# A change to a kernel

A Trainium2 kernel in Tile. Each change is traced through the code before it is run; then its result is given, and at the end why.

## The inputs

From the reference program:

~~~python
kernel_name = 'mk_flamingo_gated_d4_seqx_r8_c030b7'
~~~

The reference program's inputs, by name, type and shape:

~~~text
x: float32 [4, 256, 256]
ctx_512: float32 [4, 256, 64]
g_xattn: float32 [4]
g_ffn: float32 [4]
L0_xattn_W_k: float32 [64, 64]
L0_xattn_b_k: float32 [64]
L0_xattn_ln_gamma: float32 [256]
L0_xattn_ln_beta: float32 [256]
L0_ffn_gate_w: float32 [256, 8]
L0_ffn_gate_b: float32 [8]
L0_ffn_expert_w: float32 [8, 256, 256]
L0_ffn_expert_b: float32 [8, 256]
L1_xattn_Wq: float32 [256, 256]
L1_xattn_Wkv_expand: float32 [512, 64]
L1_xattn_Wout: float32 [256, 256]
L1_ffn_w_gate: float32 [1024, 256]
L1_ffn_w_up: float32 [1024, 256]
L1_ffn_w_down: float32 [256, 1024]
L2_xattn_Wq: float32 [64, 64]
L2_xattn_Wk: float32 [64, 64]
L2_xattn_gamma_raw: float32 []
L2_ffn_w12: float32 [8, 256, 256]
L2_ffn_w3: float32 [8, 256, 128]
L2_ffn_router_w: float32 [8, 256]
L2_ffn_expert_bias: float32 [8]
L2_ffn_sw1: float32 [1024, 256]
L2_ffn_sw2: float32 [1024, 256]
L2_ffn_sw3: float32 [256, 1024]
L3_ffn_W_router: float32 [8, 256]
L3_ffn_W_sgate: float32 [1, 256]
L3_ffn_Ws_gate_up: float32 [256, 1408]
L3_ffn_Ws_down: float32 [704, 256]
L3_ffn_We_gate_up: float32 [8, 256, 352]
L3_ffn_We_down: float32 [8, 176, 256]
~~~

## The kernel

This version passes the check below. Parts that the changes do not touch are left out, as marked.

~~~python
from contextlib import ExitStack, contextmanager
import numpy as np
import concourse.bass as bass
import concourse.tile as tile
from concourse import mybir
from concourse._compat import with_exitstack
from concourse.masks import make_identity
F32 = mybir.dt.float32
BF16 = mybir.dt.bfloat16
U32 = mybir.dt.uint32
AF = mybir.ActivationFunctionType
ALU = mybir.AluOpType
AX = mybir.AxisListType
PSUM = bass.MemoryType.PSUM
P = 128
B, S, D, C = 4, 256, 256, 64
NT = B * S // P
HT = NT // 2
TH = HT * P
KC = D // P
E = 8
H1, D1 = 16, 16
# ... lines 23 to 25 left out
TOPK2 = int(S * 0.3)
SH2, RT2 = 1024, 128
SH3, RT3 = 704, 176
RH3 = RT3 // 2
ROUND = 12582912.0
NEG = -1.0e30
LOWEST = -3.0e38
# ... lines 33 to 35 left out
CW_Q2 = CW_V1 + H1 * (D1 + 1)
CW_K2 = CW_Q2 + C
CW_END = CW_K2 + C
CHUNKS2S = [P] * (SH2 // P)
CHUNKS2R = [RT2] * E
CHUNKS3S = [min(P, SH3 - c) for c in range(0, SH3, P)]
CHUNKS3R = [RH3] * (2 * E)
@with_exitstack
def flamingo(ctx: ExitStack, tc: tile.TileContext, a: dict, out: bass.AP):
    nc = tc.nc
    const = ctx.enter_context(tc.tile_pool(name="const", bufs=1))
    wpool = ctx.enter_context(tc.tile_pool(name="wpool", bufs=13))
    xtp = ctx.enter_context(tc.tile_pool(name="xtp", bufs=2))
    xnp = ctx.enter_context(tc.tile_pool(name="xnp", bufs=6))
    tmp = ctx.enter_context(tc.tile_pool(name="tmp", bufs=4))
    small = ctx.enter_context(tc.tile_pool(name="small", bufs=4))
    pools = {}
    @contextmanager
    def psum(stage, singles, doubles):
        with ExitStack() as both:
            for n, bufs in ((1, singles), (2, doubles)):
                if bufs:
                    pools[n] = both.enter_context(
                        tc.tile_pool(name=f"ps{n}_{stage}", bufs=bufs, space=PSUM, reuse_waits="tile")
                    )
            yield
    def bank(dtype=F32):
        return pools[1].tile([P, 512 if dtype == F32 else 1024], dtype, tag="b1", name="b1")
    def banks():
        return pools[2].tile([P, 2, 512], F32, tag="b2", name="b2")
    stage = ctx.enter_context(ExitStack())
    stage.enter_context(psum("l0", 4, 2))
    def sm(shape, name, dtype=F32):
        return small.tile([P, *shape], dtype, tag=name, name=name)
    def t512(name):
        return tmp.tile([P, 512], F32, tag="t512", name=name)
    turn = [0]
    def evac(dst, src):
        turn[0] ^= 1
        if turn[0]:
            nc.vector.tensor_copy(dst, src)
        else:
            nc.scalar.copy(dst, src)
    def weights(src, width):
        w = wpool.tile([P, 1024], F32, tag="w", name="w")
        nc.sync.dma_start(w[:, :width], src)
        return w
    x = []
    xv = a["x"].rearrange("b (t p) d -> (b t) p d", p=P)
    for t in range(NT):
        xt = const.tile([P, D], F32, tag=f"x{t}", name=f"x{t}")
        nc.sync.dma_start(xt, xv[t])
        x.append(xt)
    ctxA = const.tile([C + 1, B * S], F32, tag="ctxA", name="ctxA")
    nc.sync.dma_start(ctxA, a["ctxA"])
    cw = const.tile([C + 1, CW_END], F32, tag="cw", name="cw")
    nc.sync.dma_start(cw, a["cw"])
    gates = const.tile([P, 2, 4], F32, tag="gates", name="gates")
    nc.sync.dma_start(gates[:, 0, :], a["g_xattn"].partition_broadcast(P))
    nc.sync.dma_start(gates[:, 1, :], a["g_ffn"].partition_broadcast(P))
    rows = const.tile([P, 2, D], F32, tag="rows", name="rows")
    nc.sync.dma_start(rows[:, 0, :], a["ln_gamma"].partition_broadcast(P))
    nc.sync.dma_start(rows[:, 1, :], a["ln_beta"].partition_broadcast(P))
    router = const.tile([P, KC, 3 * E + 1], F32, tag="router", name="router")
    nc.sync.dma_start(router, a["router"])
    rbias = const.tile([P, 2, E], F32, tag="rbias", name="rbias")
    nc.sync.dma_start(rbias[:, 0, :], a["gate_b"].partition_broadcast(P))
    nc.sync.dma_start(rbias[:, 1, :], a["expert_bias"].partition_broadcast(P))
    gam = const.tile([P, 1], F32, tag="gam", name="gam")
    nc.sync.dma_start(gam, a["gamma_raw"].partition_broadcast(P))
    had = const.tile([P, P], F32, tag="had", name="had")
    nc.sync.dma_start(had, a["hadamard"])
    ident = const.tile([P, P], F32, tag="ident", name="ident")
    make_identity(nc, ident)
    identb = const.tile([P, P], BF16, tag="identb", name="identb")
    nc.vector.tensor_copy(identb, ident)
    ones = const.tile([P, P], F32, tag="ones", name="ones")
    nc.gpsimd.memset(ones, 1.0)
    neghalf = const.tile([P, HT], F32, tag="neghalf", name="neghalf")
    nc.gpsimd.memset(neghalf, -0.5)
    iota = const.tile([P, E], F32, tag="iota", name="iota")
    nc.gpsimd.iota(iota, [[1, E]], base=0, channel_multiplier=0, allow_small_or_imprecise_dtypes=True)
    cmask = const.tile([P, 2, 3, P], BF16, tag="cmask", name="cmask")
    nc.gpsimd.memset(cmask, 0.0)
    for side, sign in ((0, -1), (1, 1)):
        for blk in (0, 2):
            nc.gpsimd.affine_select(
                out=cmask[:, side, blk, :], in_=cmask[:, side, blk, :], pattern=[[sign, P]],
                compare_op=ALU.is_ge, fill=NEG, base=0, channel_multiplier=-sign,
            )
    nc.scalar.activation(gates, gates, AF.Tanh)
    def gate(kind, layer):
        return gates[:, kind, layer : layer + 1]
    def layernorm(h):
        mv = sm([HT, 2], "ln_mv")
        for i in range(HT):
            st = sm([6], "ln_st")
            nc.vector.bn_stats(st, x[h * HT + i])
            nc.vector.bn_aggr(mv[:, i, :], st)
        ve = sm([HT], "ln_ve")
        nc.vector.tensor_scalar_add(ve, mv[:, :, 1], 1e-5)
        rstd = sm([HT], "ln_rstd")
        nc.gpsimd.tensor_tensor(rstd, ve, neghalf, ALU.pow)
        tiles = []
        for i in range(HT):
            xn = xnp.tile([P, D], F32, tag="xn", name="xn")
            nc.vector.tensor_scalar(
                xn, x[h * HT + i], mv[:, i, 0:1], rstd[:, i : i + 1], ALU.subtract, ALU.mult
            )
            tiles.append(xn)
        return tiles
    def transposed(tiles):
        xt = xtp.tile([P, KC, TH], F32, tag="xnT", name="xnT")
        for kc in range(KC):
            pt = bank()
            for i, xn in enumerate(tiles):
                nc.tensor.transpose(pt[:, i * P : (i + 1) * P], xn[:, kc * P : (kc + 1) * P], ident)
            evac(xt[:, kc, :], pt)
        return xt
    def project(dst, lhs, rhs):
        for kc in range(KC):
            nc.tensor.matmul(dst, lhs(kc), rhs(kc), start=kc == 0, stop=kc == KC - 1)
    def route(xt, c0, n):
        pl = bank()[:, : HT * n].rearrange("p (t e) -> p t e", e=n)
        for i in range(HT):
            project(
                pl[:, i, :], lambda kc: xt[:, kc, i * P : (i + 1) * P], lambda kc: router[:, kc, c0 : c0 + n]
            )
        return pl
    def top2(vals):
        m8 = sm([HT, E], "top_m8")
        i8 = sm([HT, E], "top_i8", U32)
        for i in range(HT):
            nc.vector.max(out=m8[:, i, :], in_=vals[:, i, :])
            nc.vector.max_index(out=i8[:, i, :], in_max=m8[:, i, :], in_values=vals[:, i, :])
        at = sm([HT, 2], "top_at")
        nc.vector.tensor_copy(at, i8[:, :, 0:2])
        mask = sm([HT, E], "top_mask")
        other = sm([HT, E], "top_other")
        io = iota.unsqueeze(1).to_broadcast([P, HT, E])
        nc.vector.tensor_tensor(mask, io, at[:, :, 0:1].to_broadcast([P, HT, E]), ALU.is_equal)
        nc.vector.tensor_tensor(other, io, at[:, :, 1:2].to_broadcast([P, HT, E]), ALU.is_equal)
        nc.vector.tensor_add(mask, mask, other)
        return mask
    def add_scaled(t, val, scale):
        nc.vector.scalar_tensor_tensor(x[t], val, scale, x[t], ALU.mult, ALU.add)
    def swiglu(dst, w, hs, xt):
        pg = banks()
        for side in range(2):
            project(
                pg[:hs, side, :],
                lambda kc: w[:, (side * KC + kc) * hs : (side * KC + kc + 1) * hs],
                lambda kc: xt[:, kc, :],
            )
        sil = t512("sil")
        nc.scalar.activation(sil[:hs, :], pg[:hs, 0, :], AF.Silu)
        nc.vector.tensor_mul(dst, pg[:hs, 1, :], sil[:hs, :])
    def swiglu_ffn(pool, xts, name, shared, routed, per_expert, shared_scale, combine):
        ws = [(weights(a[name + "_s"][j, :, : 4 * hs + D], 4 * hs + D), hs) for j, hs in enumerate(shared)]
        for h in range(2):
            hT = pool.tile([P, len(shared), TH], F32, tag="hT", name="hT")
            for j, (w, hs) in enumerate(ws):
                swiglu(hT[:hs, j, :], w, hs, xts[h])
            for i in range(HT):
                po = bank()[:, :D]
                for j, (w, hs) in enumerate(ws):
                    nc.tensor.matmul(
                        po, hT[:hs, j, i * P : (i + 1) * P], w[:hs, 4 * hs : 4 * hs + D],
                        start=j == 0, stop=j == len(ws) - 1,
                    )
                add_scaled(h * HT + i, po, shared_scale(h, i))
        for e in range(E):
            js = range(e * per_expert, (e + 1) * per_expert)
            ws = [(weights(a[name + "_r"][j, :, : 4 * routed[j] + D], 4 * routed[j] + D), routed[j]) for j in js]
            for h in range(2):
                he = pool.tile([P, per_expert, TH], F32, tag="he", name="he", bufs=3)
                for j, (w, hs) in enumerate(ws):
                    swiglu(he[:hs, j, :], w, hs, xts[h])
                for i in range(HT):
                    po = bank()[:, :D]
                    for j, (w, hs) in enumerate(ws):
                        nc.tensor.matmul(
                            po, he[:hs, j, i * P : (i + 1) * P], w[:hs, 4 * hs : 4 * hs + D],
                            start=j == 0, stop=j == len(ws) - 1,
                        )
                    add_scaled(h * HT + i, po, combine(h, i, e))
    with tc.tile_pool(name="l0a", bufs=1) as lp:
        kvT = lp.tile([C, B * S], F32, tag="kvT", name="kvT")
        for h in range(2):
            pk = bank()
            nc.tensor.matmul(
                pk[:C, :], cw[:, CW_KV0 : CW_KV0 + C], ctxA[:, h * TH : (h + 1) * TH], start=True, stop=True
            )
            evac(kvT[:, h * TH : (h + 1) * TH], pk[:C, :])
        kvn = lp.tile([P, NT, C], F32, tag="kvn", name="kvn")
        pk = bank()
        for t in range(NT):
            nc.tensor.matmul(
                pk[:, t * C : (t + 1) * C], ctxA[:, t * P : (t + 1) * P], cw[:, CW_KV0 : CW_KV0 + C],
                start=True, stop=True,
            )
        evac(kvn.rearrange("p t c -> p (t c)"), pk)
        for h in range(2):
            xt = transposed(layernorm(h))
            sim = lp.tile([P, HT, S], F32, tag="sim", name="sim", bufs=2)
            mv = sm([HT, 2], "s0_mv")
            for b in range(2):
                bb = 2 * h + b
                po = bank()
                for jc in range(2):
                    nc.tensor.matmul(
                        po[:C, :S], kvn[:, 2 * bb + jc, :], xt[:, jc, b * S : (b + 1) * S],
                        start=jc == 0, stop=jc == 1,
                    )
                oT = t512("oT0")[:C, :S]
                evac(oT, po[:C, :S])
                for it in range(2):
                    i = 2 * b + it
                    ps = bank()[:, :S]
                    nc.tensor.matmul(
                        ps, oT[:, it * P : (it + 1) * P], kvT[:, bb * S : (bb + 1) * S], start=True, stop=True
                    )
                    st = sm([6], "ln_st")
# ... lines 259 to 284 left out
    graph = const.tile([P, NT, S], F32, tag="graph", name="graph")
    def graph_rows(pool, qkT2, t, rows_of):
# ... lines 287 to 291 left out
        sim = pool.tile([P, S], F32, tag="g_sim", name="g_sim")
        sig = pool.tile([P, S], F32, tag="g_sig", name="g_sig")
        nc.vector.tensor_copy(sim, ps)
        nc.scalar.activation(sig, ps, AF.Sigmoid, scale=1.0 / 16.0)
        left = sim
        for k in range(0, TOPK2, 8):
            m8 = sm([8], "g_m8")
            nc.vector.max(out=m8, in_=left)
            if k + 8 < TOPK2:
                work = pool.tile([P, S], F32, tag="g_work", name="g_work")
# ... lines 302 to 307 left out
    def graph_batch(b, al):
        for it in range(2):
            pt = bank()[:, :S]
            for jt in range(2):
                nc.tensor.transpose(pt[:, jt * P : (jt + 1) * P], al[:, jt, it * P : (it + 1) * P], ident)
            nc.vector.tensor_add(graph[:, 2 * b + it, :], al[:, it, :], pt)
    with tc.tile_pool(name="l0f", bufs=2) as lp:
        eb = lp.tile([P, E * D], F32, tag="eb", name="eb", bufs=1)
        nc.sync.dma_start(eb, a["expert_b"].partition_broadcast(P))
        qkT2 = lp.tile([C, 2, B * S], F32, tag="qkT2", name="qkT2", bufs=1)
        for side, c0 in enumerate((CW_Q2, CW_K2)):
# ... lines 319 to 322 left out
        ws = [weights(a["expert_w"][j], KC * 2 * D) for j in range(E // 2)]
        for h in range(2):
# ... lines 325 to 330 left out
            for i in range(HT):
                t = h * HT + i
                re = lp.tile([P, E, D], F32, tag="re", name="re")
# ... lines 334 to 348 left out
                if t % 2 == 0:
                    al = lp.tile([P, 2, S], F32, tag="al", name="al")
# ... lines 351 to 353 left out
    with tc.tile_pool(name="l1", bufs=1) as l1:
        wq1 = [l1.tile([P, 2 * FF1], BF16, tag=f"wq1_{n}", name=f"wq1_{n}") for n in range(3)]
        mw = l1.tile([P, 3], F32, tag="mw", name="mw")
        rmw = l1.tile([P, 3], F32, tag="rmw", name="rmw")
# ... lines 358 to 381 left out
        with tc.tile_pool(name="l1a", bufs=2) as lp, psum("l1a", 8, 0):
            wq = weights(a["l1_wq"], KC * 4 * P)
            wo = weights(a["l1_wo"], KC * D)
            kT = lp.tile([P, 4, B * S], F32, tag="kT1", name="kT1", bufs=1)
# ... lines 386 to 394 left out
            va = lp.tile([P, NT, H1, 32], F32, tag="va1", name="va1", bufs=1)
# ... lines 396 to 403 left out
            for n in range(2):
                cm = lp.tile([P, 2, 4, 4, 32], F32, tag=f"cm1_{n}", name=f"cm1_{n}", bufs=1)
                nc.gpsimd.memset(cm, 0.0)
                cms.append(cm)
            ternary()
            def group(n):
                return slice(32 * n, 32 * (n + 1))
            def masked(side):
                pn = [bank() for _ in range(4)]
                for n in range(4):
                    nc.tensor.matmul(
                        pn[n][:, : 3 * P].rearrange("p (a k) -> p a k", a=3)[:, 0::2, :], identb,
                        cmask[:, side, 0::2, :], start=True, stop=False,
                    )
                return pn
            def maxima(b):
                tok = slice((b % 2) * S, (b % 2 + 1) * S)
                qT = lp.tile([P, 4, S], F32, tag="qT1", name="qT1")
# ... lines 422 to 427 left out
                m3 = lp.tile([P, 4, 4, 3], F32, tag="m31", name="m31")
# ... lines 429 to 459 left out
            def attended(b, qT):
                att = [lp.tile([P, H1, D1], F32, tag=f"att1_{qt}", name=f"att1_{qt}") for qt in range(2)]
                for j in range(4):
# ... lines 463 to 473 left out
                    pT = lp.tile([P, 4, 3 * P], F32, tag="pT1", name="pT1", bufs=3)
# ... lines 475 to 491 left out
                    oT = lp.tile([P, 2, S], F32, tag="oT1", name="oT1")
# ... lines 493 to 506 left out
                for qt in range(2):
# ... lines 508 to 511 left out
                    attT = lp.tile([P, D], F32, tag="attT1", name="attT1")
# ... lines 513 to 530 left out
        with tc.tile_pool(name="l1f", bufs=2) as lp:
            gdn = l1.tile([P, 1], F32, tag="gdn", name="gdn")
            nc.vector.tensor_scalar(gdn, mw[:, 2:3], gate(1, 1), 1.0 / 128.0, ALU.mult, ALU.mult)
            def rounded(dst, src, scale, work):
                nc.vector.tensor_scalar(work, src, scale, ROUND, ALU.mult, ALU.add)
                nc.vector.tensor_scalar(dst, work, ROUND, 127.0, ALU.subtract, ALU.min)
            for h in range(2):
# ... lines 538 to 551 left out
                for i in range(HT):
                    q = lp.tile([P, D], BF16, tag="xq", name="xq", bufs=4)
# ... lines 554 to 560 left out
                xqT = lp.tile([P, KC, TH], BF16, tag="xqT", name="xqT")
# ... lines 562 to 566 left out
                z = lp.tile([P, FF1 // P, TH], F32, tag="z", name="z", bufs=3)
# ... lines 568 to 579 left out
                for s in (1, 2, 4):
                    zn = lp.tile([P, FF1 // P, TH], F32, tag="z", name="z", bufs=3)
# ... lines 582 to 588 left out
                for i in range(HT):
# ... lines 590 to 601 left out
                    work = lp.tile([P, FF1], F32, tag="hwork", name="hwork")
                    hq = lp.tile([P, FF1], BF16, tag="hq", name="hq")
                    rounded(hq, pf.rearrange("p a c -> p (a c)"), hs, work)
                    pt = bank(BF16)
                    for c in range(FF1 // P):
                        nc.tensor.transpose(pt[:, c * P : (c + 1) * P], hq[:, c * P : (c + 1) * P], identb)
                    hqT = lp.tile([P, FF1], BF16, tag="hqT", name="hqT")
                    evac(hqT, pt)
                    po = bank()[:, :D]
                    for c in range(FF1 // P):
                        nc.tensor.matmul(
                            po, hqT[:, c * P : (c + 1) * P], wq1[2][:, c * D : (c + 1) * D],
                            start=c == 0, stop=c == FF1 // P - 1,
                        )
                    coef = sm([1], "q_coef")
                    nc.vector.tensor_mul(coef, hm, gdn)
                    add_scaled(h * HT + i, po, coef)
    nc.scalar.activation(gam, gam, AF.Sigmoid)
    cg = const.tile([P, 2], F32, tag="cg", name="cg")
    nc.vector.tensor_scalar(cg[:, 1:2], gam, gate(0, 2), 0.5, ALU.mult, ALU.mult)
    nc.vector.tensor_scalar(cg[:, 0:1], gam, -1.0, 1.0, ALU.mult, ALU.add)
    nc.vector.tensor_mul(cg[:, 0:1], cg[:, 0:1], gate(0, 2))
    for h in range(2):
        for i, xn in enumerate(layernorm(h)):
            t = h * HT + i
            add_scaled(t, xn, cg[:, 0:1])
            add_scaled(t, graph[:, t, :], cg[:, 1:2])
    with tc.tile_pool(name="l2f", bufs=2) as lp:
        xts, combine = [], []
        for h in range(2):
            xts.append(transposed(layernorm(h)))
            sc = sm([HT, E], "r_sc")
            nc.scalar.activation(sc, route(xts[h], E, E), AF.Sigmoid)
            sel = sm([HT, E], "r_lg")
            nc.vector.tensor_add(sel, sc, rbias[:, 1:2, :].to_broadcast([P, HT, E]))
            cwt = sm([HT, E], "r_cw")
            nc.vector.tensor_mul(cwt, top2(sel), sc)
            den = sm([HT], "r_den")
            nc.vector.tensor_reduce(den, cwt, AX.X, ALU.add)
            nc.vector.tensor_scalar_add(den, den, 1e-9)
            nc.vector.reciprocal(den, den)
            nc.vector.tensor_scalar_mul(den, den, gate(1, 2))
            nc.vector.tensor_mul(cwt, cwt, den.unsqueeze(2).to_broadcast([P, HT, E]))
            combine.append(cwt)
        swiglu_ffn(
            lp, xts, "ffn2", CHUNKS2S, CHUNKS2R, 1,
            lambda h, i: gate(1, 2), lambda h, i, e: combine[h][:, i, e : e + 1],
        )
    stage.close()
    with tc.tile_pool(name="l3a", bufs=2) as lp, psum("l3a", 8, 0):
        kT = lp.tile([P, 2, B * S], F32, tag="kT3", name="kT3", bufs=1)
        nc.sync.dma_start(kT, a["l3_kT"])
        va = lp.tile([P, NT, KV3, 32], F32, tag="va3", name="va3", bufs=1)
        nc.sync.dma_start(va, a["l3_v"])
        pads = []
        for n in range(4):
            pad = lp.tile([P, 2, G3, 4, 32], F32, tag=f"pad3_{n}", name=f"pad3_{n}", bufs=1)
            nc.gpsimd.memset(pad, 0.0)
            pads.append(pad)
        def queries(qT, ah, qt, pad):
            pt = bank()
            for g in range(G3):
                nc.tensor.transpose(
                    pt[:, g * P : (g + 1) * P], pad[:, ah, g].rearrange("p k c -> p (k c)"), ident
                )
            evac(qT[:, ah, :, qt * P : (qt + 1) * P], pt.rearrange("p (g q) -> p g q", g=G3))
        def group(k):
            return slice(32 * k, 32 * (k + 1))
        class Maxima:
            def __init__(self, b):
                self.b = b
                self.units = [(ah, qt, g0) for ah in range(2) for qt in range(2) for g0 in (0, 2)]
                self.qT = lp.tile([P, 2, G3, S], F32, tag="qT3", name="qT3")
                self.qm = lp.tile([P, 2, G3, S], F32, tag="qm3", name="qm3")
                self.pads = pads[2 * (b % 2) : 2 * (b % 2) + 2]
                for qt, pad in enumerate(self.pads):
                    if b > 1:
                        nc.gpsimd.memset(pad[:, :, :, :, D3], 0.0)
                    for ah in range(2):
                        src = tiles[2 * (b % 2) + qt].rearrange("p (a k g d) -> p a g k d", a=2, k=4, g=G3)
                        nc.gpsimd.tensor_copy(pad[:, ah, :, :, :D3], src[:, ah])
                    for ah in range(2):
                        queries(self.qT, ah, qt, pad)
            def score(self, u, k, pn, half):
                ah, qt, g0 = self.units[u]
                nc.tensor.matmul(
                    pn[:, half * S : (half + 1) * S], self.qT[group(k), ah, g0 + half, qt * P : (qt + 1) * P],
                    kT[group(k), ah, self.b * S : (self.b + 1) * S], start=True, stop=True,
                )
            def reduce(self, u, k, pn):
                ah, qt, g0 = self.units[u]
                nc.vector.tensor_reduce(
                    self.pads[qt][:, ah, g0 : g0 + 2, k, D3], pn.rearrange("p (g s) -> p g s", g=2),
                    AX.X, ALU.max, negate=True,
                )
            def finish(self, u):
                ah, qt, g0 = self.units[u]
                if g0:
                    queries(self.qm, ah, qt, self.pads[qt])
        class Sums:
            def __init__(self, b, qm):
                self.b, self.qm = b, qm
                self.units = [(ah, g0, kt) for ah in range(2) for g0 in (0, 2) for kt in range(2)]
                self.att = [lp.tile([P, H3, D3], F32, tag=f"att3_{qt}", name=f"att3_{qt}") for qt in range(2)]
                self.pT = {}
            def score(self, u, k, pn):
                ah, g0, kt = self.units[u]
                c = self.b * S + kt * P
                nc.tensor.matmul(
                    pn, kT[group(k), ah, c : c + P], self.qm[group(k), ah, g0 : g0 + 2, :], start=True, stop=True
                )
            def reduce(self, u, k, pn):
                if u not in self.pT:
                    self.pT[u] = lp.tile([P, 4, 2 * S], F32, tag="pT3", name="pT3", bufs=3)
                nc.scalar.activation(self.pT[u][:, k, :], pn, AF.Exp, scale=D3**-0.5)
            def finish(self, u):
# ... lines 718 to 728 left out
                oT = lp.tile([P, 2, S], F32, tag="oT3", name="oT3")
# ... lines 730 to 739 left out
                for qt in range(2):
                    to = self.att[qt].rearrange("p (a k g) d -> p a k g d", a=2, k=4)[:, ah, :, g0 : g0 + 2, :]
                    nc.vector.tensor_mul(to, ov[:, qt, :, :, :D3], rec[:, qt].to_broadcast([P, 4, 2, D3]))
                if u == len(self.units) - 1:
                    for qt in range(2):
                        xt = x[2 * self.b + qt]
                        nc.gpsimd.tensor_add(xt, xt, self.att[qt].rearrange("p h d -> p (h d)"))
        def matmul_set(m, mk, s, sk, u):
            ms, ss = {k: bank() for k in mk}, {k: bank() for k in sk}
            for k in mk:
                m.score(u, k, ms[k], 0)
            for k in sk:
                s.score(u, k, ss[k])
            for k in mk:
                m.score(u, k, ms[k], 1)
            for k in mk:
                m.reduce(u, k, ms[k])
            for k in sk:
                s.reduce(u, k, ss[k])
        sums = None
        for b in range(B + 1):
            if b < B and b % 2 == 0:
                tiles = layernorm(b // 2)
            mx = Maxima(b) if b < B else None
            for u in range(8):
                if mx is None or sums is None:
                    matmul_set(mx, range(4) if mx else (), sums, range(4) if sums else (), u)
                    if sums and u:
# ... lines 768 to 774 left out
                    mx.finish(u)
            if sums:
                sums.finish(7)
            sums = Sums(b, mx.qm) if mx else None
    stage.enter_context(psum("l3f", 4, 2))
    with tc.tile_pool(name="l3f", bufs=2) as lp:
        xts, combine, sgate = [], [], []
        for h in range(2):
            xts.append(transposed(layernorm(h)))
            pl = route(xts[h], 2 * E, E + 1)
            nmax = sm([HT], "r_max")
            nc.vector.tensor_reduce(nmax, pl[:, :, :E], AX.X, ALU.max, negate=True)
            pr = sm([HT, E], "r_lg")
            nc.vector.tensor_tensor(pr, pl[:, :, :E], nmax.unsqueeze(2).to_broadcast([P, HT, E]), ALU.add)
            sg = sm([HT], "r_sg")
            nc.scalar.activation(sg, pl[:, :, E], AF.Sigmoid)
            nc.vector.tensor_scalar_mul(sg, sg, gate(1, 3))
            nc.scalar.activation(pr, pr, AF.Exp)
            den = sm([HT], "r_den")
            nc.vector.tensor_reduce(den, pr, AX.X, ALU.add)
            nc.vector.reciprocal(den, den)
            nc.vector.tensor_mul(pr, pr, den.unsqueeze(2).to_broadcast([P, HT, E]))
            cwt = sm([HT, E], "r_cw")
            nc.vector.tensor_mul(cwt, top2(pr), pr)
            nc.vector.tensor_scalar_mul(cwt, cwt, gate(1, 3))
            combine.append(cwt)
            sgate.append(sg)
        swiglu_ffn(
            lp, xts, "ffn3", CHUNKS3S, CHUNKS3R, 2,
            lambda h, i: sgate[h][:, i : i + 1], lambda h, i, e: combine[h][:, i, e : e + 1],
        )
    for t in range(NT):
        nc.sync.dma_start(out[t // 2, (t % 2) * P : (t % 2 + 1) * P, :], x[t])
def _kc(w):
    n = w.shape[1]
    return w.reshape(KC, P, n).transpose(1, 0, 2).reshape(P, KC * n)
def _chunks(up_gate, down, sizes):
    gate, up = up_gate
    out = np.zeros((len(sizes), P, 4 * max(sizes) + D), np.float32)
    c = 0
    for j, hs in enumerate(sizes):
        out[j, :, : 2 * hs] = _kc(gate[:, c : c + hs])
        out[j, :, 2 * hs : 4 * hs] = _kc(up[:, c : c + hs])
        out[j, :hs, 4 * hs : 4 * hs + D] = down[c : c + hs]
        c += hs
    return out
def _layout(i):
    ctx = i["ctx_512"].reshape(B * S, C)
    one = np.ones((1, B * S), np.float32)
    cw = np.zeros((C + 1, CW_END), np.float32)
    cw[:C, CW_KV0 : CW_KV0 + C] = i["L0_xattn_W_k"].T
    cw[C, CW_KV0 : CW_KV0 + C] = i["L0_xattn_b_k"]
    wkv, wq = i["L1_xattn_Wkv_expand"], i["L1_xattn_Wq"]
    wq1 = np.zeros((D, 4 * P), np.float32)
    for h in range(H1):
        rows = slice(h * D1, (h + 1) * D1)
        k0 = 32 * h
        cw[:C, CW_K1 + k0 : CW_K1 + k0 + D1] = wkv[rows].T
        cw[C, CW_K1 + k0 + D1] = 1.0
        v0 = CW_V1 + h * (D1 + 1)
        cw[:C, v0 : v0 + D1] = wkv[D + h * D1 : D + (h + 1) * D1].T
        cw[C, v0 + D1] = 1.0
        wq1[:, k0 : k0 + D1] = wq[rows].T
    cw[:C, CW_Q2 : CW_Q2 + C] = i["L2_xattn_Wq"].T
    cw[:C, CW_K2 : CW_K2 + C] = i["L2_xattn_Wk"].T
    router = np.concatenate(
        [i["L0_ffn_gate_w"], i["L2_ffn_router_w"].T, i["L3_ffn_W_router"].T, i["L3_ffn_W_sgate"].T], axis=1
    )
    had = np.ones((1, 1), np.float32)
    while had.shape[0] < P:
        had = np.block([[had, had], [had, -had]])
    kT = np.zeros((2, 4, 32, B * S), np.float32)
    kT[:, :, :D3] = ctx.T.reshape(2, 4, D3, B * S)
    kT[:, :, D3] = 1.0
    va = np.zeros((B * S, KV3, 32), np.float32)
    va[:, :, :D3] = ctx.reshape(B * S, KV3, D3)
    va[:, :, D3] = 1.0
    w12, w3 = i["L2_ffn_w12"], i["L2_ffn_w3"]
    gu, dn = i["L3_ffn_We_gate_up"], i["L3_ffn_We_down"]
    sgu = i["L3_ffn_Ws_gate_up"]
    ew = i["L0_ffn_expert_w"].reshape(E // 2, 2, KC, P, D).transpose(0, 3, 2, 1, 4)
    a = {
        "x": i["x"],
        "ctxA": np.concatenate([ctx.T, one]),
        "cw": cw,
        "g_xattn": i["g_xattn"],
        "g_ffn": i["g_ffn"],
        "ln_gamma": i["L0_xattn_ln_gamma"],
        "ln_beta": i["L0_xattn_ln_beta"],
        "router": router.reshape(KC, P, -1).transpose(1, 0, 2),
        "gate_b": i["L0_ffn_gate_b"],
        "expert_bias": i["L2_ffn_expert_bias"],
        "gamma_raw": i["L2_xattn_gamma_raw"].reshape(1),
        "hadamard": had,
        "expert_w": ew.reshape(E // 2, P, KC * 2 * D),
        "expert_b": i["L0_ffn_expert_b"].reshape(E * D),
        "l1_wq": _kc(wq1),
        "l1_wo": _kc(i["L1_xattn_Wout"].T),
        "l1_w0": i["L1_ffn_w_gate"].T.reshape(KC, P, FF1),
        "l1_w1": i["L1_ffn_w_up"].T.reshape(KC, P, FF1),
        "l1_w2": i["L1_ffn_w_down"].T.reshape(2, 4, P, D).transpose(0, 2, 1, 3).reshape(2, P, FF1),
        "l3_kT": kT.reshape(2, P, B * S).transpose(1, 0, 2),
        "l3_v": va.reshape(NT, P, KV3, 32).transpose(1, 0, 2, 3),
        "ffn2_s": _chunks((i["L2_ffn_sw1"].T, i["L2_ffn_sw2"].T), i["L2_ffn_sw3"].T, CHUNKS2S),
        "ffn2_r": np.concatenate(
            [_chunks((w12[e, :RT2].T, w12[e, RT2:].T), w3[e].T, [RT2]) for e in range(E)]
        ),
        "ffn3_s": _chunks((sgu[:, :SH3], sgu[:, SH3:]), i["L3_ffn_Ws_down"], CHUNKS3S),
        "ffn3_r": np.concatenate(
            [_chunks((gu[e, :, :RT3], gu[e, :, RT3:]), dn[e], [RH3] * 2) for e in range(E)]
        ),
    }
    return {n: np.ascontiguousarray(v) for n, v in a.items()}
def kernel(**inputs):
    import concourse.bacc as bacc
    from concourse.bass_utils import run_bass_kernel_spmd
    arrays = _layout({n: np.asarray(v) for n, v in inputs.items()})
    nc = bacc.Bacc("TRN2", target_bir_lowering=False, num_devices=1)
    args = {
        n: nc.dram_tensor(f"in_{n}_dram", v.shape, mybir.dt.from_np(v.dtype), kind="ExternalInput").ap()
        for n, v in arrays.items()
    }
    out = nc.dram_tensor("out_dram", (B, S, D), F32, kind="ExternalOutput").ap()
    with tile.TileContext(nc) as tc:
        flamingo(tc, args, out)
    r = run_bass_kernel_spmd(nc, [{f"in_{n}_dram": v for n, v in arrays.items()}], core_ids=[0])
    return r.results[0]["out_dram"]
~~~

## The check

Each version is built for the chip and then run in the instruction-level simulator with its race detector on. The run must end, and the outputs must be finite and agree with the reference within bounds. A version can fail by a data race, a semaphore race, a deadlock, NaN or inf, wrong values, a read of memory that it has not written, or a refusal by the build. The simulator fills memory that was never written with NaN and refuses most reads of bytes that still belong to an earlier tile. Tile gives a tile its slot at its first write; tiles of one tag take their slots in the order in which the code first writes them, while other ready work may be reordered; a deadlock over slots is found when the kernel is built. The race detector takes semaphore waits and drains, with what follows from them, as order. Queue order serves between TensorE's matmuls and transposes, except in the row-tile case below; on another engine it does not order a compute instruction's write after an earlier compute instruction's read, whatever the distance. It also counts as data races, when nothing orders them, two engines on one PSUM bank and 32-partition quadrant, reads included; two matmuls from different row tiles of one tiling mode into one bank and quadrant; and two Pool instructions in which different Q7 cores both read or both write the same 16 partitions, the cores being counted from each operand's start partition. A wait on an engine's compute instruction covers its earlier compute instructions. Most reads of SBUF or PSUM bytes last written under another tensor's name are refused, padding included.

## Change 1, to the kernel above

~~~diff
--- before.py
+++ after.py
@@ -39,14 +39,15 @@
 CHUNKS2S = [P] * (SH2 // P)
 CHUNKS2R = [RT2] * E
 CHUNKS3S = [min(P, SH3 - c) for c in range(0, SH3, P)]
-CHUNKS3R = [RH3] * (2 * E)
+NB = (2 * B * S + E * (P - 1)) // P
+W3R = KC * 2 * RT3 + 2 * D
 @with_exitstack
 def flamingo(ctx: ExitStack, tc: tile.TileContext, a: dict, out: bass.AP):
     nc = tc.nc
     const = ctx.enter_context(tc.tile_pool(name="const", bufs=1))
-    wpool = ctx.enter_context(tc.tile_pool(name="wpool", bufs=13))
+    wpool = ctx.enter_context(tc.tile_pool(name="wpool", bufs=11))
     xtp = ctx.enter_context(tc.tile_pool(name="xtp", bufs=2))
-    xnp = ctx.enter_context(tc.tile_pool(name="xnp", bufs=6))
+    xnp = ctx.enter_context(tc.tile_pool(name="xnp", bufs=10))
     tmp = ctx.enter_context(tc.tile_pool(name="tmp", bufs=4))
     small = ctx.enter_context(tc.tile_pool(name="small", bufs=4))
     pools = {}
@@ -124,6 +125,29 @@
                 compare_op=ALU.is_ge, fill=NEG, base=0, channel_multiplier=-sign,
             )
     nc.scalar.activation(gates, gates, AF.Tanh)
+    rows_in = tc.dram_tile([NB * P, D], F32, name="rows_in")
+    rows_out = tc.dram_tile([NB * P, D], F32, name="rows_out")
+    zero = const.tile([P, D], F32, tag="zero", name="zero")
+    nc.gpsimd.memset(zero, 0.0)
+    nc.sync.dma_start(
+        rows_in.rearrange("(n p) d -> p n d", p=P), zero.unsqueeze(1).to_broadcast([P, NB, D])
+    )
+    onesb = const.tile([P, P], BF16, tag="onesb", name="onesb")
+    nc.gpsimd.memset(onesb, 1.0)
+    before = const.tile([P, P], BF16, tag="before", name="before")
+    nc.gpsimd.affine_select(
+        out=before, in_=onesb, pattern=[[1, P]], compare_op=ALU.is_ge, fill=0.0, base=-1, channel_multiplier=-1
+    )
+    lower = const.tile([P, E, E], F32, tag="lower", name="lower")
+    nc.gpsimd.memset(lower, 1.0)
+    nc.gpsimd.affine_select(
+        out=lower, in_=lower, pattern=[[1, E], [-1, E]], compare_op=ALU.is_ge, fill=0.0, base=-1,
+        channel_multiplier=0,
+    )
+    block = const.tile([P, NB], F32, tag="block", name="block")
+    nc.gpsimd.iota(block, [[1, NB]], base=0, channel_multiplier=0, allow_small_or_imprecise_dtypes=True)
+    part = const.tile([P, 1], F32, tag="part", name="part")
+    nc.gpsimd.iota(part, [[1, 1]], base=0, channel_multiplier=1, allow_small_or_imprecise_dtypes=True)
     def gate(kind, layer):
         return gates[:, kind, layer : layer + 1]
     def layernorm(h):
@@ -162,7 +186,7 @@
                 pl[:, i, :], lambda kc: xt[:, kc, i * P : (i + 1) * P], lambda kc: router[:, kc, c0 : c0 + n]
             )
         return pl
-    def top2(vals):
+    def top2(vals, hot=None):
         m8 = sm([HT, E], "top_m8")
         i8 = sm([HT, E], "top_i8", U32)
         for i in range(HT):
@@ -170,13 +194,96 @@
             nc.vector.max_index(out=i8[:, i, :], in_max=m8[:, i, :], in_values=vals[:, i, :])
         at = sm([HT, 2], "top_at")
         nc.vector.tensor_copy(at, i8[:, :, 0:2])
+        if hot is None:
+            hot = sm([2, HT, E], "top_hot")
+        io = iota.unsqueeze(1).to_broadcast([P, HT, E])
+        for n in range(2):
+            nc.vector.tensor_tensor(hot[:, n], io, at[:, :, n : n + 1].to_broadcast([P, HT, E]), ALU.is_equal)
         mask = sm([HT, E], "top_mask")
-        other = sm([HT, E], "top_other")
-        io = iota.unsqueeze(1).to_broadcast([P, HT, E])
-        nc.vector.tensor_tensor(mask, io, at[:, :, 0:1].to_broadcast([P, HT, E]), ALU.is_equal)
-        nc.vector.tensor_tensor(other, io, at[:, :, 1:2].to_broadcast([P, HT, E]), ALU.is_equal)
-        nc.vector.tensor_add(mask, mask, other)
+        nc.vector.tensor_add(mask, hot[:, 0], hot[:, 1])
         return mask
+    class Dispatch:
+        def __init__(self, name, pool, hot, combine):
+            self.name, self.pool = name, pool
+            mask = self.sm([NT + 1, E], "d_mask", BF16)
+            nc.gpsimd.memset(mask[:, NT, :], 0.0)
+            nc.vector.tensor_add(mask[:, :NT, :], hot[:, 0], hot[:, 1])
+            pr = bank()[:, : (NT + 1) * E].rearrange("p (t e) -> p t e", e=E)
+            nc.tensor.matmul(pr, before, mask, start=True, stop=False)
+            for t in range(NT):
+                nc.tensor.matmul(
+                    pr[:, t + 1 :, :], onesb, mask[:, t : t + 1, :].to_broadcast([P, NT - t, E]),
+                    start=False, stop=t == NT - 1, skip_group_check=True,
+                )
+            nb = self.sm([E], "d_nb")
+            nc.vector.tensor_scalar(nb, pr[:, NT, :], 1.0 / P, 0.5 - 0.5 / P, ALU.mult, ALU.add)
+            nc.vector.tensor_scalar_add(nb, nb, ROUND)
+            nc.vector.tensor_scalar(nb, nb, ROUND, None, ALU.subtract)
+            before_e = self.sm([E, E], "d_before")
+            nc.vector.tensor_mul(before_e, lower, nb.unsqueeze(1).to_broadcast([P, E, E]))
+            first = self.sm([E], "d_first")
+            nc.vector.tensor_reduce(first, before_e, AX.X, ALU.add)
+            end = self.sm([E], "d_end")
+            nc.vector.tensor_add(end, first, nb)
+            nc.vector.tensor_scalar_mul(first, first, float(P))
+            place = self.sm([NT, E], "d_place")
+            nc.vector.tensor_tensor(place, pr[:, :NT, :], first.unsqueeze(1).to_broadcast([P, NT, E]), ALU.add)
+            pick = self.sm([2, NT, E], "d_pick")
+            nc.vector.tensor_mul(pick, hot, place.unsqueeze(1).to_broadcast([P, 2, NT, E]))
+            at = self.sm([2, NT], "d_at")
+            nc.vector.tensor_reduce(at, pick, AX.X, ALU.add)
+            self.at = self.sm([2, NT], "d_row", U32)
+            nc.vector.tensor_copy(self.at, at)
+            ended = self.sm([NB, E], "d_ended")
+            nc.vector.tensor_tensor(
+                ended, block.unsqueeze(2).to_broadcast([P, NB, E]), end.unsqueeze(1).to_broadcast([P, NB, E]),
+                ALU.is_ge,
+            )
+            of = self.sm([NB], "d_of")
+            nc.vector.tensor_reduce(of, ended, AX.X, ALU.add)
+            nc.vector.tensor_scalar(of, of, float(E - 1), float(P), ALU.min, ALU.mult)
+            self.of = self.sm([NB], "d_of", U32)
+            nc.vector.tensor_scalar(self.of, of, part, None, ALU.add)
+            nc.vector.tensor_mul(pick, hot, combine.unsqueeze(1).to_broadcast([P, 2, NT, E]))
+            self.coef = self.sm([2, NT], "d_coef")
+            nc.vector.tensor_reduce(self.coef, pick, AX.X, ALU.add)
+        def sm(self, shape, name, dtype=F32):
+            return self.pool.tile([P, *shape], dtype, tag=name, name=name, bufs=1)
+        def indices(self, ap):
+            return bass.IndirectOffsetOnAxis(ap=ap, axis=0)
+        def send(self, tiles):
+            for t, xn in enumerate(tiles):
+                for n in range(2):
+                    sent = nc.gpsimd.indirect_dma_start(
+                        out=rows_in, out_offset=self.indices(self.at[:, n, t : t + 1]), in_=xn, in_offset=None
+                    )
+                    if t + n:
+                        tc.declare_no_dep(sent.ins, group=self.name, reason="all pairs have rows of their own")
+                    tc.add_to_no_dep_group(self.name, sent.ins)
+        def blocks(self, src, width):
+            for n in range(NB):
+                w = self.pool.tile([P, width], F32, tag="d_w", name="d_w", bufs=4)
+                nc.gpsimd.indirect_dma_start(
+                    out=w, out_offset=None, in_=src, in_offset=self.indices(self.of[:, n : n + 1])
+                )
+                xb = self.pool.tile([P, D], F32, tag="d_x", name="d_x", bufs=6)
+                nc.sync.dma_start(xb, rows_in[n * P : (n + 1) * P, :])
+                pt = bank()[:, :D]
+                for kc in range(KC):
+                    nc.tensor.transpose(pt[:, kc * P : (kc + 1) * P], xb[:, kc * P : (kc + 1) * P], ident)
+                xbT = self.pool.tile([P, KC, P], F32, tag="d_xT", name="d_xT", bufs=3)
+                evac(xbT.rearrange("p k t -> p (k t)"), pt)
+                yield n, xbT, w
+        def receive(self, n, y):
+            nc.sync.dma_start(rows_out[n * P : (n + 1) * P, :], y)
+        def collect(self):
+            for t in range(NT):
+                for n in range(2):
+                    y = self.pool.tile([P, D], F32, tag="d_yt", name="d_yt", bufs=8)
+                    nc.gpsimd.indirect_dma_start(
+                        out=y, out_offset=None, in_=rows_out, in_offset=self.indices(self.at[:, n, t : t + 1])
+                    )
+                    add_scaled(t, y, self.coef[:, n, t : t + 1])
     def add_scaled(t, val, scale):
         nc.vector.scalar_tensor_tensor(x[t], val, scale, x[t], ALU.mult, ALU.add)
     def swiglu(dst, w, hs, xt):
@@ -190,34 +297,31 @@
         sil = t512("sil")
         nc.scalar.activation(sil[:hs, :], pg[:hs, 0, :], AF.Silu)
         nc.vector.tensor_mul(dst, pg[:hs, 1, :], sil[:hs, :])
-    def swiglu_ffn(pool, xts, name, shared, routed, per_expert, shared_scale, combine):
-        ws = [(weights(a[name + "_s"][j, :, : 4 * hs + D], 4 * hs + D), hs) for j, hs in enumerate(shared)]
-        for h in range(2):
-            hT = pool.tile([P, len(shared), TH], F32, tag="hT", name="hT")
+    def shared_weights(name, sizes):
+        return [(weights(a[name + "_s"][j, :, : 4 * hs + D], 4 * hs + D), hs) for j, hs in enumerate(sizes)]
+    def shared_ffn(pool, ws, h, xt, scale):
+        hT = pool.tile([P, len(ws), TH], F32, tag="hT", name="hT")
+        for j, (w, hs) in enumerate(ws):
+            swiglu(hT[:hs, j, :], w, hs, xt)
+        for i in range(HT):
+            po = bank()[:, :D]
             for j, (w, hs) in enumerate(ws):
-                swiglu(hT[:hs, j, :], w, hs, xts[h])
-            for i in range(HT):
-                po = bank()[:, :D]
-                for j, (w, hs) in enumerate(ws):
-                    nc.tensor.matmul(
-                        po, hT[:hs, j, i * P : (i + 1) * P], w[:hs, 4 * hs : 4 * hs + D],
-                        start=j == 0, stop=j == len(ws) - 1,
-                    )
-                add_scaled(h * HT + i, po, shared_scale(h, i))
+                nc.tensor.matmul(
+                    po, hT[:hs, j, i * P : (i + 1) * P], w[:hs, 4 * hs : 4 * hs + D],
+                    start=j == 0, stop=j == len(ws) - 1,
+                )
+            add_scaled(h * HT + i, po, scale(i))
+    def routed_ffn(pool, xts, name, routed, combine):
         for e in range(E):
-            js = range(e * per_expert, (e + 1) * per_expert)
-            ws = [(weights(a[name + "_r"][j, :, : 4 * routed[j] + D], 4 * routed[j] + D), routed[j]) for j in js]
+            w, hs = weights(a[name + "_r"][e, :, : 4 * routed + D], 4 * routed + D), routed
             for h in range(2):
-                he = pool.tile([P, per_expert, TH], F32, tag="he", name="he", bufs=3)
-                for j, (w, hs) in enumerate(ws):
-                    swiglu(he[:hs, j, :], w, hs, xts[h])
+                he = pool.tile([P, TH], F32, tag="he", name="he", bufs=3)
+                swiglu(he[:hs, :], w, hs, xts[h])
                 for i in range(HT):
                     po = bank()[:, :D]
-                    for j, (w, hs) in enumerate(ws):
-                        nc.tensor.matmul(
-                            po, he[:hs, j, i * P : (i + 1) * P], w[:hs, 4 * hs : 4 * hs + D],
-                            start=j == 0, stop=j == len(ws) - 1,
-                        )
+                    nc.tensor.matmul(
+                        po, he[:hs, i * P : (i + 1) * P], w[:hs, 4 * hs : 4 * hs + D], start=True, stop=True
+                    )
                     add_scaled(h * HT + i, po, combine(h, i, e))
     with tc.tile_pool(name="l0a", bufs=1) as lp:
         kvT = lp.tile([C, B * S], F32, tag="kvT", name="kvT")
@@ -643,10 +747,10 @@
             nc.vector.tensor_scalar_mul(den, den, gate(1, 2))
             nc.vector.tensor_mul(cwt, cwt, den.unsqueeze(2).to_broadcast([P, HT, E]))
             combine.append(cwt)
-        swiglu_ffn(
-            lp, xts, "ffn2", CHUNKS2S, CHUNKS2R, 1,
-            lambda h, i: gate(1, 2), lambda h, i, e: combine[h][:, i, e : e + 1],
-        )
+        ws = shared_weights("ffn2", CHUNKS2S)
+        for h in range(2):
+            shared_ffn(lp, ws, h, xts[h], lambda i: gate(1, 2))
+        routed_ffn(lp, xts, "ffn2", RT2, lambda h, i, e: combine[h][:, i, e : e + 1])
     stage.close()
     with tc.tile_pool(name="l3a", bufs=2) as lp, psum("l3a", 8, 0):
         kT = lp.tile([P, 2, B * S], F32, tag="kT3", name="kT3", bufs=1)
@@ -778,9 +882,15 @@
             sums = Sums(b, mx.qm) if mx else None
     stage.enter_context(psum("l3f", 4, 2))
     with tc.tile_pool(name="l3f", bufs=2) as lp:
-        xts, combine, sgate = [], [], []
+        ws = shared_weights("ffn3", CHUNKS3S)
+        xns, xts, sgate = [], [], []
+        hot = lp.tile([P, 2, NT, E], F32, tag="hot", name="hot", bufs=1)
+        combine = lp.tile([P, NT, E], F32, tag="combine", name="combine", bufs=1)
         for h in range(2):
-            xts.append(transposed(layernorm(h)))
+            half = slice(h * HT, (h + 1) * HT)
+            tiles = layernorm(h)
+            xns += tiles
+            xts.append(transposed(tiles))
             pl = route(xts[h], 2 * E, E + 1)
             nmax = sm([HT], "r_max")
             nc.vector.tensor_reduce(nmax, pl[:, :, :E], AX.X, ALU.max, negate=True)
@@ -794,15 +904,32 @@
             nc.vector.tensor_reduce(den, pr, AX.X, ALU.add)
             nc.vector.reciprocal(den, den)
             nc.vector.tensor_mul(pr, pr, den.unsqueeze(2).to_broadcast([P, HT, E]))
-            cwt = sm([HT, E], "r_cw")
-            nc.vector.tensor_mul(cwt, top2(pr), pr)
-            nc.vector.tensor_scalar_mul(cwt, cwt, gate(1, 3))
-            combine.append(cwt)
+            top2(pr, hot[:, :, half])
+            nc.vector.tensor_scalar_mul(combine[:, half], pr, gate(1, 3))
             sgate.append(sg)
-        swiglu_ffn(
-            lp, xts, "ffn3", CHUNKS3S, CHUNKS3R, 2,
-            lambda h, i: sgate[h][:, i : i + 1], lambda h, i, e: combine[h][:, i, e : e + 1],
-        )
+        disp = Dispatch("ffn3", lp, hot, combine)
+        disp.send(xns)
+        shared_ffn(lp, ws, 0, xts[0], lambda i: sgate[0][:, i : i + 1])
+        for n, xbT, w in disp.blocks(a["ffn3_r"], W3R):
+            pg = bank()[:, : 2 * RT3]
+            project(pg, lambda kc: xbT[:, kc, :], lambda kc: w[:, kc * 2 * RT3 : (kc + 1) * 2 * RT3])
+            hb = lp.tile([P, RT3], F32, tag="hb", name="hb")
+            nc.scalar.activation(hb, pg[:, :RT3], AF.Silu)
+            nc.vector.tensor_mul(hb, hb, pg[:, RT3:])
+            pt = bank()[:, : 2 * P]
+            for c in range(2):
+                nc.tensor.transpose(pt[:RH3, c * P : (c + 1) * P], hb[:, c * RH3 : (c + 1) * RH3], ident)
+            hbT = lp.tile([P, 2, P], F32, tag="hbT", name="hbT")
+            evac(hbT[:RH3].rearrange("p c t -> p (c t)"), pt[:RH3, :])
+            po = bank()[:, :D]
+            for c in range(2):
+                c0 = KC * 2 * RT3 + c * D
+                nc.tensor.matmul(po, hbT[:RH3, c, :], w[:RH3, c0 : c0 + D], start=c == 0, stop=c == 1)
+            y = lp.tile([P, D], F32, tag="yb", name="yb", bufs=3)
+            evac(y, po)
+            disp.receive(n, y)
+        shared_ffn(lp, ws, 1, xts[1], lambda i: sgate[1][:, i : i + 1])
+        disp.collect()
     for t in range(NT):
         nc.sync.dma_start(out[t // 2, (t % 2) * P : (t % 2 + 1) * P, :], x[t])
 def _kc(w):
@@ -818,6 +945,12 @@
         out[j, :hs, 4 * hs : 4 * hs + D] = down[c : c + hs]
         c += hs
     return out
+def _blocks(up, down):
+    n = up.shape[2]
+    out = np.zeros((E, P, KC * n + down.shape[1] * D), np.float32)
+    out[:, :, : KC * n] = up.reshape(E, KC, P, n).transpose(0, 2, 1, 3).reshape(E, P, KC * n)
+    out[:, : down.shape[2], KC * n :] = down.transpose(0, 2, 1, 3).reshape(E, down.shape[2], -1)
+    return out.reshape(E * P, -1)
 def _layout(i):
     ctx = i["ctx_512"].reshape(B * S, C)
     one = np.ones((1, B * S), np.float32)
@@ -880,9 +1013,7 @@
             [_chunks((w12[e, :RT2].T, w12[e, RT2:].T), w3[e].T, [RT2]) for e in range(E)]
         ),
         "ffn3_s": _chunks((sgu[:, :SH3], sgu[:, SH3:]), i["L3_ffn_Ws_down"], CHUNKS3S),
-        "ffn3_r": np.concatenate(
-            [_chunks((gu[e, :, :RT3], gu[e, :, RT3:]), dn[e], [RH3] * 2) for e in range(E)]
-        ),
+        "ffn3_r": _blocks(gu, dn.reshape(E, 2, RH3, D)),
     }
     return {n: np.ascontiguousarray(v) for n, v in a.items()}
 def kernel(**inputs):
~~~

### Trace

1. The hunks in order.
 - Constants: `CHUNKS3R` goes; `NB` and `W3R` arrive; `wpool` drops from 13 to 11 slots and `xnp` rises from 6 to 10.
 - Setup: DRAM tiles `rows_in` and `rows_out`; const tiles `zero`, `onesb`, `before`, `lower`, `block`, `part`.
 - `top2`: optional `hot` of shape [P, 2, HT, E].
 - `Dispatch`: routing arithmetic in the `l3f` pool, every `sm` tile with `bufs=1`; then `send`, `blocks`, `receive`, `collect`.
 - `swiglu_ffn` splits into `shared_weights`, `shared_ffn` and `routed_ffn`.
 - Layer 2 call: the same work in the same order.
 - Layer 3: `hot` and `combine` tiles, then dispatch around the two halves of the shared part.
 - Host: `_blocks` lays out `ffn3_r`.

2. Constants. `NB` = (2·1024 + 8·127)//128 = 3064//128 = 23. With 2048 pairs over 8 experts, the sum of ceil(c/128) is at most floor(3064/128) = 23, so no row passes 2943. `W3R` = 2·2·176 + 512 = 1216 floats. `_blocks` gives KC·n = 2·352 = 704, plus 2·256, which is 1216 columns and E·P = 1024 rows. The two agree.

3. Weight slots. Layer 2 takes 8 shared chunks and then one per expert, against 11 slots. Layer 3 takes 6 (704 = 5·128 + 64). The shared chunks are loaded before use and no later weight is requested before they can drain. Eleven suffice. `xnp` must hold the 8 tiles in `xns` until `send`; 10 slots hold them.

4. Setup tiles. `before` keeps ones where −1 + i − k ≥ 0, so before[k, i] = 1 for k < i: a strict prefix through `lhsT.T @ rhs`. `lower` keeps e − e' − 1 ≥ 0, so e' < e. `onesb` is written by a memset before `affine_select` reads it. `zero` is set before the DMA that fills all 23·128 rows of `rows_in`, so padding rows are zero and not unwritten.

5. `top2`. In layer 2, `hot` is a small tile and both planes are written in `for n in range(2)` before the add. In layer 3, `hot[:, :, half]` selects token tiles 0–3, then 4–7; both halves are complete before `Dispatch`. `iota` covers 8 columns. The planes agree with the old mask.

6. Prefix counts in PSUM. `pr` is 72 columns of one bank. The first matmul, `start=True`, covers all 72 and sets their bits. At t=0 the ones matmul adds into tiles 1–8, at t=3 into 4–8, at t=7 into tile 8 only. All are on TensorE at full 128 rows, so one row tile. By the Trainium skill's page on PSUM, a matmul without `first_mm` adds where the bit is set. The mask's ninth plane is zeroed by `nc.gpsimd.memset(mask[:, NT, :], 0.0)`, so `pr[:, NT, :]` is the total count. Only tile 8 is covered by the matmul with `stop`; `skip_group_check=True` stands on it, and the Trainium skill says `last_mm` has no effect on hardware.

7. Rounding. Count 128k gives k + 0.496 and rounds to k; count 128k + 1 gives k + 0.504 and rounds to k + 1. Zero gives zero. So `nb` is the ceiling. `first` is the exclusive sum, scaled by 128 only after `end` is formed. `place` = rank + 128·first. `d_at` (F32) and `d_row` (U32) have different tags, so the conversion `nc.vector.tensor_copy(self.at, at)` crosses two slots.

8. Tags of the `sm` tiles in `Dispatch`, one by one: `d_mask`, `d_nb`, `d_before`, `d_first`, `d_end`, `d_place`, `d_pick`, `d_at`, `d_row`, `d_ended`, `d_of`, `d_of`, `d_coef`. `d_pick` is one tile, rewritten under the same handle after its reduction, an ordinary write after a read. `d_of`, however, is requested twice: `of = self.sm([NB], "d_of")` and `self.of = self.sm([NB], "d_of", U32)`.

9. Do these two share a slot? `sm` returns `self.pool.tile(..., tag=name, name=name, bufs=1)`, and both calls pass the same string, so the tag has one slot for two distinct tiles. The differing dtype does not enter the tag. The F32 `of` takes the slot at its first write, the reduction over `ended`. It is then rewritten in place by the min and mult.

10. When may the slot pass to the U32 tile? Its first write is `nc.vector.tensor_scalar(self.of, of, part, None, ALU.add)`. That same instruction is the last reader of the F32 `of`. The old tile's release depends on all its accessors, this instruction included. The instruction needs the slot before it can be placed, and the slot is freed only after the instruction. That is a cycle of one instruction. Could reordering open it? No: no other instruction writes `self.of` earlier, and none can take this instruction's read away. Only one `Dispatch` is made, and it makes it unconditionally at `disp = Dispatch("ffn3", lp, hot, combine)`.

11. Does anything refuse the kernel earlier, while it is being traced? The `sm` call itself only names a tile, since the slot comes at the first write. VectorE takes one PSUM tensor input in each new operation: `pr` with SBUF `first`, and `hb` with `pg`. `part` is a [P, 1] F32 scalar. GpSimd touches only SBUF and DRAM. Matmul operands are bf16 with bf16 in `Dispatch` and fp32 with fp32 in the blocks. The indirect DMAs go through the gpsimd queue, as gathers and scatters must. No refusal shows in the printed lines.

12. Space in `l3f`: `d_w` 4·4864 = 19456 bytes, `hT` 2·12288 = 24576, `d_yt` 8192, `d_x` 6144, and small tiles, against the old `hT` plus `he` of 12288. `wpool` gives back 8 KiB and `xnp` takes 4. Growth is modest; a total cannot be formed with lines left out.

13. Remaining places. `send` scatters to distinct rows, since each pair has its own place, so dropping the dependence between scatters is sound; the first keeps its dependence on the zero fill and the readers of `rows_in` still follow. In `blocks`, n=0, 11 and 22 gather rows expert·128 + p, with the expert capped at 7, so within 1024. `hbT` partitions 88–127 are never read. `collect` reads `rows_out` rows written by `receive`, all 23 blocks. None of these fails before step 10.

14. Weighing. The routing arithmetic closes. The fault in step 10 lies in one instruction and holds on every schedule: a one-slot tag whose new tile is first written by the last reader of its old tile. Such a wait is found while the kernel is built, before simulation. The forecast is a deadlock over the `d_of` slot.

Verdict before the run: it deadlocks (chance of passing: 4 in 100).

### Result

The version deadlocked.

~~~text
DeadlockException: Deadlock detected!
Tile d_of_5745 (needed by I-5746, InstTensorScalarPtr from kernel.py::246) is waiting for a slot of tag 'd_of' (without tag= or offset=, a tile's tag is its name) of pool 'l3f' (bufs=1); all of that tag's slots are held by d_of_5742.
Tile d_x_6079 (needed by I-6080, InstDMACopy from kernel.py::270) is waiting for a slot of tag 'd_x' (without tag= or offset=, a tile's tag is its name) of pool 'l3f' (bufs=6); all of that tag's slots are held by d_x_5911, d_x_5939, d_x_5967, d_x_5995, d_x_6023, d_x_6051.
If the tiles on a line above must be live at the same time, raise bufs= for their tag or give some of them another tag.
  line 1029, in kernel: with tile.TileContext(nc) as tc:
~~~

## Trying a fix

Step 10 found this fault. `d_of_5742` is the F32 `of` that holds the only slot, and `d_of_5745` is the U32 `self.of` that I-5746 must write while reading `of`. The `d_x_6079` line is likely a consequence: no weight gather can run without `self.of`.

~~~diff
--- before.py
+++ after.py
@@ -243,5 +243,5 @@
             nc.vector.tensor_reduce(of, ended, AX.X, ALU.add)
             nc.vector.tensor_scalar(of, of, float(E - 1), float(P), ALU.min, ALU.mult)
-            self.of = self.sm([NB], "d_of", U32)
+            self.of = self.sm([NB], "d_of_row", U32)
             nc.vector.tensor_scalar(self.of, of, part, None, ALU.add)
             nc.vector.tensor_mul(pick, hot, combine.unsqueeze(1).to_broadcast([P, 2, NT, E]))
~~~

With a tag of its own, `self.of` gets a slot while `of` is still live, so the weight gathers can start and the `d_x` ring can drain. The extra slot holds 23 words per partition, 92 bytes before padding. No other tag in `Dispatch` is requested for two live tiles. What remains is what the deadlock hid: the simulator's view of the ungrouped scatters, the indirect offsets and the numbers themselves, all traced as sound but not yet run. Chance of passing: 80 in 100.

The patched version stopped with an error in the simulator.

~~~text
RuntimeError: Attempt to read from psum tensor b1_5711 but that data is in the middle of an accumulation group. 
~~~

### A second try, on top of the first

The slot deadlock is gone; the build ends, and a second fault that it hid shows. `b1_5711` is likely `pr`. Its first matmul opens all nine planes (72 columns) with `start=True, stop=False`. The matmul at t adds only to planes t+1 to 8, and `stop=t == NT - 1` is true at t=7 alone, on plane 8. The group is still open when `nb` and `place` read `pr`; the simulator refuses that. Step 6 took the partial `stop` as harmless from the hardware's rule. The change's only `stop` on `pr`, at t=7 with `skip_group_check=True`, left the group open. A repair can put the group's last matmul over all nine planes, but only after every addition. Plane NT of `mask` is zero, so `onesb` times it, broadcast over nine planes, adds nothing and can carry that `stop`. The order of the sums stays as written.

~~~diff
--- before.py
+++ after.py
@@ -214,6 +214,9 @@
                 nc.tensor.matmul(
                     pr[:, t + 1 :, :], onesb, mask[:, t : t + 1, :].to_broadcast([P, NT - t, E]),
-                    start=False, stop=t == NT - 1, skip_group_check=True,
+                    start=False, stop=False, skip_group_check=True,
                 )
+            nc.tensor.matmul(
+                pr, onesb, mask[:, NT : NT + 1, :].to_broadcast([P, NT + 1, E]), start=False, stop=True
+            )
             nb = self.sm([E], "d_nb")
             nc.vector.tensor_scalar(nb, pr[:, NT, :], 1.0 / P, 0.5 - 0.5 / P, ALU.mult, ALU.add)
~~~

The closing matmul covers the same 72 columns as the opening one, and every plane read later belongs to a closed group. It adds exact zeros where the bits are already set, and `nb` and `place` keep their values. It needs no extra tile. The risk is that the closing matmul meets the group check after the partial ones, or that scatters, gathers and final values, which have not yet been seen to pass, hold another fault. Chance of passing: 77 in 100.

The patched version passed the check.

The run confirms that the separate tag ends the deadlock and that the closing matmul, with its `stop`, permits the reads; the patched version was not run on a chip. The separate tag cures the deadlock. The closing matmul only quiets the simulator's group check: it adds zeros, and on hardware the sums are the same without it and `last_mm` has no effect. Three claims are false. "No other tag in `Dispatch` is requested for two live tiles": `d_w`, `d_x` and `d_yt` are rings. "after every addition": the closing matmul may itself add. "the ungrouped scatters": `send` adds every scatter to one no-dependence group.

## Why change 1 failed

A tile's slot is held until its last accessor, by the language's release per tile. Before the change there was no `Dispatch` and no `d_of` tag.

The second rule comes from the second run: the simulator refuses a read of PSUM data whose accumulation group is open. That the tile is `pr` is inferred: the message names neither the read nor the columns, but the version with a `stop` over all nine planes passes. The old `project` opened and closed one region. On hardware, by the Trainium skill's page on PSUM, a synchronised read of a partial sum is allowed.

On a chip. The build stops while the instructions are being ordered, so no program exists and nothing reaches a chip.

The trace in hindsight. The deciding steps are 8 to 10, which found the shared `d_of` tag and the one-instruction cycle; they hold, and the message confirms them by name.

Step 6 had the sums right but leaned on `skip_group_check=True` and on the hardware's rule for `last_mm`. The simulator still refused the read, so step 14's "The routing arithmetic closes" did not settle what would happen after the deadlock. Step 12 left the space total open; the patched version was built and passed.

To carry over. When a helper uses its name argument as the tag with `bufs=1`, list every call's string: two tiles under one tag deadlock if the first is still used by the second's first write or by anything that must come after it. For a PSUM group in the simulator, check also that a `stop` has closed it before any of it is read; here the `stop` on a matmul with `skip_group_check=True` had not.
